# A change to a kernel

A Trainium2 kernel in raw Bass. Each change is traced through the code before it is run; then its result is given, and at the end why.

## The inputs

From the reference program:

~~~python
kernel_name = 'mk_gnn_resnorm_d4_gnn_r8_45e1c8'
~~~

The reference program's inputs, by name, type and shape:

~~~text
x: float32 [6250, 128]
src: int32 [106250]
dst: int32 [106250]
L0_gnn_W: float32 [128, 128]
L0_gnn_att_src: float32 [4, 32]
L0_gnn_att_dst: float32 [4, 32]
L0_gnn_bias: float32 [128]
L1_gnn_W1: float32 [128, 128]
L1_gnn_b1: float32 [128]
L1_gnn_W2: float32 [128, 1]
L1_gnn_b2: float32 [1]
L1_gnn_W4: float32 [128, 128]
L1_gnn_b4: float32 [128]
L2_gnn_Wq: float32 [128, 128]
L2_gnn_Wk: float32 [128, 128]
L2_gnn_Wv: float32 [128, 128]
L2_gnn_W_gcn: float32 [128, 128]
L2_gnn_b_gcn: float32 [128]
L2_gnn_W_lin: float32 [128, 128]
L2_gnn_b_lin: float32 [128]
L3_gnn_eps: float32 []
L3_gnn_W1: float32 [128, 128]
L3_gnn_b1: float32 [128]
L3_gnn_g1: float32 [128]
L3_gnn_be1: float32 [128]
L3_gnn_W2: float32 [128, 128]
L3_gnn_b2: float32 [128]
L3_gnn_g2: float32 [128]
L3_gnn_be2: float32 [128]
~~~

## The kernel

This version passes the check below. Parts that the changes do not touch are left out, as marked.

~~~python
import numpy as np
from contextlib import ExitStack
import concourse.bass as bass
from concourse import mybir
P = 128
N = 6250
E = 106250
D = 128
H = 4
HC = D // H
NB = -(-N // P)
LAST = N - (NB - 1) * P
CB = 7
NCH = NB // CB
# ... lines 15 to 29 left out
WS = D + H + 1
WAB = 2 * D
# ... lines 32 to 40 left out
class Chain:
    def __init__(self, eng, sem):
        self.eng, self.sem, self.n, self.i, self.per = eng, sem, 0, None, 0
# ... lines 44 to 51 left out
    def wait(self):
        self.eng.wait_ge(self.sem, self.n if self.i is None else self.i * self.per + self.n)
    def link(self, ins):
        self.mark(ins)
        self.wait()
def gnn(nc, a, out, table, rel):
    ctx = ExitStack()
    with ctx:
# ... lines 60 to 64 left out
        AB = sb("AB", [P, NB + 1, WAB])
        sums = sb("sums", [P, NB + 1, WS])
# ... lines 67 to 70 left out
        ABf = AB[:, :, :].rearrange("p b c -> p (b c)")
# ... lines 72 to 83 left out
        msg = sb("msg", [P, 2 * BT, WS])
# ... lines 85 to 119 left out
        den = sb("den", [P, CB, H])[:, :, :]
        top = sb("top", [P, 3 * H])
        bound = sb("bound", [P, NB, H])
        own = sb("own", [P, NB, H])
        scal = sb("scal", [P, 12])
        sx = sb("sx", [P, 1])
        bnst = sb("bnst", [P, NFM + 1, 6])
        bnmv = sb("bnmv", [P, 8])
        bank = [ctx.enter_context(nc.psum_tensor(f"bank{i}", [P, 512], F32)) for i in range(8)]
        semaphores = {}
        def sem(phase, name):
            key = f"{phase}_{name}"
            if key not in semaphores:
                semaphores[key] = nc.alloc_semaphore(key)
            return semaphores[key]
        def clear_semaphores():
            nc.clear_and_free_semaphores(list(semaphores.values()))
            semaphores.clear()
            nc.all_engine_barrier()
        def chunk(t, c, of=slice(None)):
            return t[:, bass.ds(c * CB, CB), of]
        def table_rows(l, c):
            return table[l].rearrange("(b p) c -> p b c", p=P)[:, bass.ds(c * CB, CB), :]
        def first_blocks(eng, tile, count):
            return nc.values_load_multi_w_load_instructions(
                blk[0:1, bass.ds(tile, count)], engines=[eng.engine], min_val=0, max_val=NB - 1,
                skip_runtime_bounds_check_because="every dst is below N")[1]
# ... lines 147 to 153 stand in the diff
            seq.wait()
            pass_gate(dve, S)
            for j in range(nb - 1):
                seq.mark(dve.bn_aggr(mv[:, h, j, :], stats[:, h, j, :]))
            seq.wait()
            pass_gate(dve, S)
            dve.bn_aggr(mv[:, h, nb - 1, :], stats[:, h, nb - 1, :]).then_inc(S("var"), 1)
        def root(act, S, m, h, nb):
            act.wait_ge(S("var"), m + 1)
            act.activation(rstd[:, h, 0:nb], mv[:, h, 0:nb, 1], ACT.Sqrt, bias=eps_ln[:, :]).then_inc(S("root"), 1)
        def scale_and_shift(dve, seq, S, m, h, nb, mask):
            r = rstd[:, h, 0:nb]
            dve.wait_ge(S("root"), m + 1)
            seq.link(dve.reciprocal(r, r))
            seq.link(dve.tensor_tensor(r, r, mask, ALU.mult))
            dve.scalar_tensor_tensor(shift[:, h, 0:nb], mv[:, h, 0:nb, 0], -1.0, r, op0=ALU.mult,
                                     op1=ALU.mult).then_inc(S("norm"), 1)
        def apply(act, S, m, h, nb, to, done):
            act.wait_ge(S("norm"), m + 1)
            for j in range(nb):
                act.activation(to(j), tmps[h][:, j:j + 1, :], ACT.Identity, scale=rstd[:, h, j:j + 1],
                               bias=shift[:, h, j:j + 1]).then_inc(S(done), 1)
        def in_turn(eng, step):
            with eng.Fori(0, NCH // 2) as g:
                step(g * 2, 0)
                step(g * 2 + 1, 1)
            step(NCH - 1, 0)
        def in_turn_counted(eng, seq, marks, step):
            with eng.Fori(0, NCH // 2) as g:
                seq.enter(g, 2 * marks)
                step(g * 2, 0)
                step(g * 2 + 1, 1)
                seq.leave(NCH // 2)
            step(NCH - 1, 0)
        def turn_chunk(pe, S, c, h, of, ready, more=0):
            for b, (lo, hi) in enumerate(((0, 4), (4, CB))):
# ... lines 190 to 192 left out
                for j in range(lo, hi):
                    t = pe.transpose(bank[b][:, (j - lo) * P:(j - lo + 1) * P], of[h][:, j, :], ident[:, :])
                t.then_inc(S("turned"), 1)
        def take_chunk(act, S, c, outs):
            act.wait_ge(S("out"), c * outs + 1)
            for b, (lo, hi) in enumerate(((0, 4), (4, CB))):
                act.wait_ge(S("turned"), c * 2 + b + 5)
                act.activation(xTs[:, lo:hi, :], bank[b][:, 0:(hi - lo) * P].rearrange("p (b c) -> p b c", c=P),
                               ACT.Copy).then_inc(S("xT"), 1)
        def prepare():
            def S(name):
                return sem("prep", name)
            dst_t = tmp[:, :, :].bitcast(I32)
            src_t = res[:, :, :].bitcast(I32)
            src_f = AB[:, 0:IC, 0:P]
            to_turn = [relv[:, c, :] for c in range(IC)] + [src_f[:, c, :] for c in range(IC)]
            loads = [(wA[:, 0:D], a["L0_gnn_W"]),
# ... lines 210 to 212 left out
                     (col["b2"][:, :], a["L1_gnn_b2"].partition_broadcast(P)),
                     (row["w2"][:, :], a["L1_gnn_W2"].rearrange("k o -> (k o)").partition_broadcast(P)),
                     (W["q"][:, :], a["L2_gnn_Wq"]), (W["k"][:, :], a["L2_gnn_Wk"]), (W["v"][:, :], a["L2_gnn_Wv"]),
                     (W["gcn"][:, :], a["L2_gnn_W_gcn"]), (W["lin"][:, :], a["L2_gnn_W_lin"]),
                     (W["w1"][:, :], a["L3_gnn_W1"]), (W["w2"][:, :], a["L3_gnn_W2"]),
                     (col["eps"][:, :], a["L3_gnn_eps"].partition_broadcast(P))]
            loads += [(row[r][:, :], a[name].partition_broadcast(P)) for r, name in
                      (("bias", "L0_gnn_bias"), ("b1", "L1_gnn_b1"), ("b4", "L1_gnn_b4"), ("blin", "L2_gnn_b_lin"))]
            loads += [(col[c][:, :], a[name].rearrange("(p o) -> p o", o=1)) for c, name in
                      (("bg", "L2_gnn_b_gcn"), ("lb1", "L3_gnn_b1"), ("g1", "L3_gnn_g1"), ("be1", "L3_gnn_be1"),
                       ("lb2", "L3_gnn_b2"), ("g2", "L3_gnn_g2"), ("be2", "L3_gnn_be2"))]
            with nc.Block() as block:
                @block.sync
                def _(sp):
                    sp.wait_ge(S("filled"), 1)
                    t0 = (IC - 1) * P
                    for v, name in ((dst_t, "dst"), (src_t, "src")):
                        e = a[name]
                        sp.dma_start(v[:, 0:IC - 1, :], e[0:t0 * P].rearrange("(c p e) -> p c e", p=P, e=P)).then_inc(S("idx"), 16)
                        sp.dma_start(v[0:FULL - t0, IC - 1, :], e[t0 * P:FULL * P].rearrange("(p e) -> p e", e=P)).then_inc(S("idx"), 16)
                        sp.dma_start(v[FULL - t0:FULL - t0 + 1, IC - 1, 0:REST],
                                     e[FULL * P:E].rearrange("(p e) -> p e", p=1)).then_inc(S("idx"), 16)
                    sp.dma_start(blk[0:1, BT:BT + FULL], a["dst"][0:FULL * P].rearrange("(t e) -> e t", e=P)[0:1, :],
                                 allow_slow_non_contiguous=True).then_inc(S("first"), 16)
                    sp.dma_start(blk[0:1, BT + FULL:BT + FULL + 1],
# ... lines 238 to 243 stand in the diff
                @block.gpsimd
                def _(pool):
                    seq = Chain(pool, S("pool"))
                    seq.mark(pool.memset(dst_t[:, IC - 1, :], FAR))
                    seq.mark(pool.memset(src_t[:, IC - 1, :], 0))
                    seq.mark(pool.memset(blk[:, :], 0))
                    seq.link(pool.memset(X[:, NB - 1, :], 0.0))
                    pool.sem_inc(S("filled"), 1)
                    seq.mark(pool.memset(ident[:, :], 0.0))
                    seq.mark(pool.memset(hmask[:, :], 1.0))
                    seq.mark(pool.memset(valid[:, :], 1.0))
                    seq.mark(pool.memset(ones[:, :], 1.0))
                    seq.mark(pool.memset(eps_ln[:, :], LN_EPS))
                    seq.mark(pool.iota(node[:, :], pattern=[[P, 2]], base=0, channel_multiplier=1,
                                       allow_small_or_imprecise_dtypes=True))
                    seq.link(pool.iota(iota[:, :], pattern=[[1, 2 * P]], base=0, channel_multiplier=0,
                                       allow_small_or_imprecise_dtypes=True))
                    seq.mark(pool.affine_select(out=ident[:, :], in_=ident[:, :], compare_op=ALU.not_equal, fill=1.0,
                                                base=0, pattern=[[-1, P]], channel_multiplier=1))
                    seq.mark(pool.affine_select(out=valid[:, NB - 1:NB], in_=valid[:, NB - 1:NB], compare_op=ALU.is_ge,
                                                fill=0.0, base=LAST - 1, pattern=[[0, 1]], channel_multiplier=-1))
                    seq.link(pool.affine_select(out=hmask[:, :], in_=hmask[:, :], compare_op=ALU.is_ge, fill=0.0,
                                                base=0, pattern=[[-HC, H]], channel_multiplier=1))
                    seq.link(pool.affine_select(out=hmask[:, :], in_=hmask[:, :], compare_op=ALU.is_ge, fill=0.0,
                                                base=HC - 1, pattern=[[HC, H]], channel_multiplier=-1))
                    pool.sem_inc(S("consts"), 1)
                    seq.mark(pool.memset(sums[:, :, :], 0.0))
                    seq.mark(pool.memset(AB[:, NB, :], 0.0))
                    seq.mark(pool.memset(rows[:, :, 2 * D:2 * D + 1], 1.0))
                    seq.mark(pool.memset(parts[:, NB, :, :], 0.0))
# ... lines 274 to 280 stand in the diff
                    act.wait_ge(S("wt"), 1)
                    act.activation(W["t"][:, :], bank[4][:, 0:P], ACT.Copy).then_inc(S("wt_sb"), 1)
                    act.activation(W["qT"][:, :], bank[4][:, P:2 * P], ACT.Copy).then_inc(S("wt_sb"), 1)
                    act.activation(W["kT"][:, :], bank[4][:, 2 * P:3 * P], ACT.Copy).then_inc(S("wt_sb"), 1)
                    act.activation(W["linT"][:, :], bank[4][:, 3 * P:4 * P], ACT.Copy).then_inc(S("wt_sb"), 1)
                    act.activation(W["w1T"][:, :], bank[5][:, 0:P], ACT.Copy).then_inc(S("wt_sb"), 1)
                    act.activation(W["w2T"][:, :], bank[5][:, P:2 * P], ACT.Copy).then_inc(S("wt_sb"), 1)
                    act.wait_ge(S("wp"), 1)
                    act.activation(wA[:, D:D + 2 * H], bank[6][:, 0:2 * H], ACT.Copy).then_inc(S("act"), 1)
                    act.activation(W["KQ"][:, :], bank[6][:, P:2 * P], ACT.Copy).then_inc(S("act"), 1)
                    act.activation(wG[:, :], bank[6][:, 2 * P:3 * P], ACT.Copy, scale=ALPHA).then_inc(S("act"), 1)
                    act.wait_ge(S("act"), 3)
                @block.tensor
                def _(pe):
                    pe.wait_ge(S("consts"), 1)
                    pe.wait_ge(S("weights"), 1)
                    for b, w in enumerate((wA[:, 0:D], W["q"][:, :], W["k"][:, :], W["lin"][:, :])):
                        pe.transpose(bank[4][:, b * P:(b + 1) * P], w, ident[:, :])
                    pe.transpose(bank[5][:, 0:P], W["w1"][:, :], ident[:, :])
                    pe.transpose(bank[5][:, P:2 * P], W["w2"][:, :], ident[:, :]).then_inc(S("wt"), 1)
                    pe.wait_ge(S("tof"), 1)
                    for j, v in enumerate(to_turn):
                        pe.transpose(bank[j // 4][:, (j % 4) * P:(j % 4 + 1) * P], v, ident[:, :]).then_inc(S("turned"), 1)
                    pe.wait_ge(S("wt_sb"), 6)
                    pe.wait_ge(S("att"), 1)
# ... lines 306 to 310 left out
                def _(dve):
                    seq = Chain(dve, S("dve"))
                    dve.wait_ge(S("idx"), 16 * 6)
                    seq.link(dve.tensor_scalar(firsti[:, :], dst_t[:, :, 0], N - 1, None, op0=ALU.min))
                    seq.link(dve.tensor_scalar(firsti[:, :], firsti[:, :], 7, 7, op0=ALU.logical_shift_right,
                                               op1=ALU.logical_shift_left))
                    seq.link(dve.tensor_copy(firstf[:, :], firsti[:, :]))
                    seq.mark(dve.tensor_copy(src_f, src_t))
                    seq.link(dve.tensor_tensor(relv[:, :, :], dst_t, firstf[:, :].unsqueeze(2).broadcast_to([P, IC, P]),
# ... lines 320 to 326 left out
                    seq.mark(dve.tensor_scalar(att[:, 0:H], hmask[:, :], col["as"][:, :], None, op0=ALU.mult))
                    seq.mark(dve.tensor_scalar(att[:, H:2 * H], hmask[:, :], col["ad"][:, :], None, op0=ALU.mult))
                    seq.link(dve.tensor_scalar(W["gram"][:, :], ones[:, :], col["bg"][:, :], None, op0=ALU.mult))
# ... lines 330 to 335 left out
                    seq.link(dve.scalar_tensor_tensor(row["blin"][:, :], bank[7][:, 0:P], ALPHA, row["blin"][:, :],
                                                      op0=ALU.mult, op1=ALU.add))
        def project():
            def S(name):
                return sem("proj", name)
            with nc.Block() as block:
                @block.tensor
                def _(pe):
                    pe.sem_inc(S("turned"), 1)
                    with pe.Fori(0, NCH) as c:
# ... lines 346 to 360 left out
                def _(act):
                    with act.Fori(0, NCH) as c:
                        act.wait_ge(S("turned"), c * CB + 1)
                        act.activation(res[:, :, :], chunk(X, c), ACT.Copy).then_inc(S("res"), 1)
                        for j in range(CB):
                            act.wait_ge(S("turned"), c * CB + j + 2)
                            act.activation(xT[:, j % 2, :], bank[j % 2][:, 0:P], ACT.Copy).then_inc(S("xT"), 1)
# ... lines 368 to 371 left out
                def _(dve):
                    seq = Chain(dve, S("dve"))
                    dve.sem_inc(S("out_free"), 2)
                    with dve.Fori(0, NCH) as c:
                        for j in range(CB):
                            dve.wait_ge(S("out"), c * CB + j + 1)
                            dve.tensor_copy(AB[:, bass.ds(c * CB + j, 1), 0:D + 2 * H],
                                            bank[2 + j % 2][:, 0:D + 2 * H].unsqueeze(1)).then_inc(S("out_free"), 1)
                    dve.wait_ge(S("out_free"), 2 + NB)
                    a_s, a_d = AB[:, 0:NB, D:D + H], AB[:, 0:NB, D + H:D + 2 * H]
                    dve.tensor_reduce(top[:, 0:H], a_s.rearrange("p b h -> p h b"), axis=AX.X, op=ALU.max).then_inc(S("top"), 1)
                    dve.wait_ge(S("topT"), 1)
                    seq.link(dve.tensor_reduce(top[0:H, H:H + 1], bank[4][0:H, 0:P], axis=AX.X, op=ALU.max))
                    dve.tensor_scalar(top[0:H, 2 * H:3 * H], ident[0:H, 0:H], top[0:H, H:H + 1], None,
                                      op0=ALU.mult).then_inc(S("diag"), 1)
                    seq.link(dve.tensor_tensor(own[:, :, :], a_s, a_d, ALU.add))
                    seq.mark(dve.scalar_tensor_tensor(own[:, :, :], own[:, :, :], SLOPE, own[:, :, :],
                                                      op0=ALU.mult, op1=ALU.max))
                    dve.wait_ge(S("gmax"), 1)
                    seq.link(dve.tensor_tensor(bound[:, :, :], a_d, bank[5][:, 0:H].unsqueeze(1).broadcast_to([P, NB, H]), ALU.add))
                    seq.link(dve.scalar_tensor_tensor(bound[:, :, :], bound[:, :, :], SLOPE, bound[:, :, :],
                                                      op0=ALU.mult, op1=ALU.max))
                    seq.link(dve.scalar_tensor_tensor(AB[:, 0:NB, D + 2 * H:D + 3 * H], bound[:, :, :], -RANGE, own[:, :, :],
                                                      op0=ALU.add, op1=ALU.max))
                    seq.link(dve.tensor_tensor(own[:, :, :], own[:, :, :], AB[:, 0:NB, D + 2 * H:D + 3 * H], ALU.subtract))
                    dve.sem_inc(S("selfz"), 1)
                    rest = AB[:, 0:NB, D + H:D + 3 * H]
                    left = tmp[:, :, :].rearrange("p c d -> p (c d)")[:, 0:NB * 2 * H].rearrange("p (b c) -> p b c", b=NB)
                    for part in range(3):
                        seq.link(dve.tensor_copy(parts[:, 0:NB, part, :], rest))
                        if part < 2:
                            seq.link(dve.tensor_tensor(left, rest, parts[:, 0:NB, part, :], ALU.subtract))
                            rest = left
                @block.sync
                def _(sp):
                    with sp.Fori(0, NCH) as c:
                        sp.wait_ge(S("out_free"), 2 + (c + 1) * CB)
                        sp.dma_start(table_rows(0, c), chunk(AB, c, slice(0, D + H))).then_inc(S("stored"), 16)
                    sp.wait_ge(S("stored"), 16 * NCH)
        def gather_all(pool, l, S, width, taken, before, extra):
# ... lines 412 to 418 left out
            with pool.Fori(1, ITERS) as i:
# ... lines 420 to 430 left out
        def stage_indices(act, S, i, q):
            act.activation(idx[:, q * BT:(q + 1) * BT], srcI[:, bass.ds(i * RT + (q + RB) * BT, BT)],
                           ACT.Copy).then_inc(S("staged"), 1)
# ... lines 434 to 436 left out
        def add_sums(dve, S, tile, k, block, width):
            dve.wait_ge(S("summed"), tile + 1)
            dve.wait_ge(S("added"), tile + 2)
            to = sums[:, bass.ds(block, 2), 0:width]
            dve.tensor_tensor(to, to, bank[4 + k % 2][:, 0:2 * width].rearrange("p (b c) -> p b c", b=2),
                              ALU.add).then_inc(S("added"), 1)
# ... lines 443 to 448 left out
        def load_rel(sp, S):
# ... lines 450 to 453 left out
            with sp.Fori(1, ITERS) as i:
# ... lines 455 to 460 left out
        def mark_edges(dve, S, to, s, q, rounds, b):
# ... lines 462 to 465 left out
            dve.tensor_scalar(to[:, q % 2, b, :], relB[:, q, :], node[:, b:b + 1], None,
# ... lines 467 to 475 left out
        def distance(act, S, t0, k, of, width):
            act.wait_ge(S("hot"), t0 + k + 1)
            act.activation(dist[:, k, 0:width], iota[:, 0:width], ACT.Abs, scale=-1.0,
                           bias=of[:, bass.ds(t0 + k, 1)]).then_inc(S("dist"), 1)
# ... lines 480 to 483 left out
        def sum_zeros(pe, S, width):
            for k in range(BT):
                sum_in_bank(pe, S, k, [ident[:, :]] * 2, iota[:, 0:1].broadcast_to([P, width]), width)
        def add_tile(dve, S, after, k, block, width):
            dve.wait_ge(S("summed"), after + 1)
            dve.wait_ge(S("added"), after + 1)
            to = sums[:, bass.ds(block, 2), 0:width]
            dve.tensor_tensor(to, to, bank[4 + k][:, 0:2 * width].rearrange("p (b c) -> p b c", b=2),
                              ALU.add).then_inc(S("added"), 1)
        def edges0():
            def S(name):
                return sem("e0", name)
            split = parts[:, :, :, :].rearrange("p b s c -> p b (s c)")
            with nc.Block() as block:
# ... lines 498 to 504 left out
                def _(pe):
                    sum_zeros(pe, S, WS)
# ... lines 507 to 509 left out
                    with pe.Fori(0, ITERS) as i:
                        first = first_blocks(pe, i * RT + 3 * BT, RT)
                        for q in range(RB):
# ... lines 513 to 515 left out
                            for k in range(BT):
# ... lines 517 to 519 left out
                                sum_in_bank(pe, S, k, [onehot[:, m + k, b * P:(b + 1) * P] for b in range(2)], msg[:, m + k, :], WS)
                @block.scalar
                def _(act):
# ... lines 523 to 538 left out
                    with act.Fori(0, ITERS) as i:
# ... lines 540 to 543 left out
                def _(dve):
                    dve.sem_inc(S("added"), 1)
                    seq = Chain(dve, S("dve"))
                    def scores(s, q, rounds, step):
                        sc, a_s = score[:, q % 2, :, :], rows[:, q * BT:(q + 1) * BT, D:D + H]
                        of_dst = ofdst[:, :, :]
                        if step == 0:
# ... lines 551 to 553 left out
                            seq.mark(dve.tensor_reduce(of_dst, bank[q % 2][:, 0:BT * 6 * H].rearrange("p (k s c) -> p k c s", k=BT, s=3),
                                                       axis=AX.X, op=ALU.add))
                        if step == 1:
                            seq.wait()
                            dve.wait_ge(S(f"landed{q}"), rounds * 16 * BT)
                            seq.mark(dve.tensor_tensor(sc, a_s, of_dst[:, :, 0:H], ALU.add))
                        if step == 2:
                            seq.wait()
                            seq.mark(dve.scalar_tensor_tensor(sc, sc, SLOPE, sc, op0=ALU.mult, op1=ALU.max))
                        if step == 3:
                            seq.wait()
# ... lines 565 to 570 left out
                    with dve.Fori(0, ITERS) as i:
                        seq.enter(i, 3 * RB)
                        first = first_blocks(dve, i * RT, RT)
                        for q in range(RB):
# ... lines 575 to 577 left out
                            def message(k):
                                if k == 0:
                                    dve.wait_ge(S("weighed"), i * RB + q + 1)
                                w = msg[:, m + k, D:D + H].unsqueeze(2).broadcast_to([P, H, HC])
                                dve.tensor_tensor(msg[:, m + k, 0:D].rearrange("p (h c) -> p h c", h=H),
                                                  rows[:, q * BT + k, 0:D].rearrange("p (h c) -> p h c", h=H), w,
                                                  ALU.mult).then_inc(S("msgs"), 1)
                            scores(*scored, 0)
                            mark_edges(dve, S, onehotTb, *marked, 0)
                            scores(*scored, 1)
                            mark_edges(dve, S, onehotTb, *marked, 1)
                            scores(*scored, 2)
                            for k in range(BT):
                                if k == 1:
                                    scores(*scored, 3)
                                add_tile(dve, S, t0 + k, k, first[q * BT + k], WS)
                                message(k)
                        seq.leave(ITERS)
                    blks = first_blocks(dve, ITERS * RT, BT)
                    for k in range(BT):
                        add_tile(dve, S, ITERS * RT + k, k, blks[k], WS)
        def nodes0():
            def S(name):
                return sem("n0", name)
            PAIRS = -(-CB // 2)
            with nc.Block() as block:
                @block.vector
                def _(dve):
                    seq = Chain(dve, S("dve"))
                    def sums_to_x(c, h):
                        t = tmps[h]
                        acc, w0 = chunk(sums, c, slice(0, D)), chunk(selfw, c)
# ... lines 610 to 637 stand in the diff
                    pe.sem_inc(S("out"), 1)
                    def step(c, h):
                        turn_chunk(pe, S, c, h, ress, "res", 2 * CB)
                        for p in range(PAIRS):
                            pe.wait_ge(S("xT"), c * 2 + p // 2 + 3)
                            pe.wait_ge(S("ab"), c * PAIRS + p + 1)
                            for j in range(2 * p, min(2 * p + 2, CB)):
                                to = bank[2 + p][:, (j % 2) * 2 * D:(j % 2 + 1) * 2 * D]
                                t = pe.matmul(to, xTs[:, j, :], wB[:, :], start=True, stop=True)
                            t.then_inc(S("out"), 1)
                    in_turn(pe, step)
                @block.scalar
                def _(act):
                    act.sem_inc(S("ab"), PAIRS)
                    act.sem_inc(S("xT"), 2)
                    act.sem_inc(S("res"), 2 * CB)
                    def step(c, h):
                        root(act, S, c, h, CB)
                        act.wait_ge(S("turned"), c * 2 + 2)
                        act.wait_ge(S("kept"), c + 1)
# ... lines 658 to 663 stand in the diff
                            act.wait_ge(S("out"), c * PAIRS + p + 2)
                            act.activation(AB[:, bass.ds(c * CB + 2 * p, n), :], bank[2 + p][:, 0:n * 2 * D].rearrange("p (b c) -> p b c", b=n),
                                           ACT.Copy).then_inc(S("ab"), 1)
                    step(0, 0)
                    with act.Fori(0, NCH // 2) as g:
                        for h in (1, 0):
                            step(g * 2 + 2 - h, h)
                            to_AB(g * 2 + 1 - h)
                    to_AB(NCH - 1)
                @block.sync
                def _(sp):
                    with sp.Fori(0, NCH) as c:
                        sp.wait_ge(S("kept"), c + 3)
                        sp.dma_start(table_rows(1, c)[:, :, D:2 * D], chunk(X, c)).then_inc(S("stored"), 16)
                        sp.wait_ge(S("ab"), (c + 2) * PAIRS)
                        sp.dma_start(table_rows(1, c)[:, :, 0:D], chunk(AB, c, slice(0, D))).then_inc(S("stored"), 16)
                    sp.wait_ge(S("stored"), 2 * 16 * NCH)
        def edges1():
            def S(name):
                return sem("e1", name)
            with nc.Block() as block:
                @block.gpsimd
                def _(pool):
                    gather_all(pool, 1, S, 2 * D, S("summed"), BT, True)
                @block.sync
# ... lines 689 to 691 left out
                def _(pe):
# ... lines 693 to 695 left out
                    for q in range(2):
                        spread(pe, S, q, q, blks[q * BT:(q + 1) * BT], onehotT, AB[:, :, 0:D], D)
                    with pe.Fori(0, ITERS) as i:
                        first = first_blocks(pe, i * RT + 3 * BT, RT)
                        for q in range(RB):
                            t0, m = i * RT + q * BT, (q % 2) * BT
                            pe.wait_ge(S("scored"), t0 + BT)
                            spread(pe, S, i * RB + q + 2, q, first[q * BT:(q + 1) * BT], onehotT, AB[:, :, 0:D], D)
# ... lines 704 to 709 left out
                def _(act):
                    def gates_and_onehot(s, q):
                        m = (q % 2) * BT
                        gate = score[:, q % 2, :, 0]
# ... lines 714 to 716 left out
                        act.activation(gate, logit[:, q % 2, :], ACT.Sigmoid, bias=col["b2"][:, :]).then_inc(S("gated"), 1)
                        distance(act, S, s * BT, 2, relF, 2 * P)
                        act.wait_ge(S("gated"), 2 * s + 3)
                        act.activation(minus[:, :], gate, ACT.Copy, scale=-1.0).then_inc(S("gated"), 1)
# ... lines 721 to 724 left out
                        for k in range(BT):
                            act.wait_ge(S("dist"), s * BT + k + 1)
                            act.activation(onehot[:, m + k, :], dist[:, k, :], ACT.Relu, scale=minus[:, k:k + 1],
                                           bias=gate[:, k:k + 1]).then_inc(S("hot"), 1)
# ... lines 729 to 731 left out
                    with act.Fori(0, ITERS) as i:
# ... lines 733 to 736 left out
                def _(dve):
# ... lines 738 to 744 left out
                    def logit_of(s, q, k):
                        if k == 0:
                            seq.wait()
# ... lines 748 to 750 left out
                        dve.scalar_tensor_tensor(d, d, 0.0, row["w2"][:, :], op0=ALU.max, op1=ALU.mult,
                                                 accum_out=logit[:, q % 2, k:k + 1]).then_inc(S("scored"), 1)
                    dve.tensor_tensor(AB[:, 0:NB, 0:D], AB[:, 0:NB, 0:D], row["b1"][:, :].unsqueeze(1).broadcast_to([P, NB, D]),
                                      ALU.add).then_inc(S("b1"), 1)
# ... lines 755 to 760 left out
                    with dve.Fori(0, ITERS) as i:
                        seq.enter(i, RB)
                        first = first_blocks(dve, i * RT, RT)
                        for q in range(RB):
                            t0, s, qn = i * RT + q * BT, i * RB + q + 1, (q + 1) % RB
                            marked = s + 1, (q + 2) % RB, i + (1 if q + 2 < RB else 2)
                            def add(k):
                                add_tile(dve, S, t0 + k, k, first[q * BT + k], D + 1)
                            add(0)
                            mark_edges(dve, S, onehotT, *marked, 0)
                            add(1)
                            mark_edges(dve, S, onehotT, *marked, 1)
                            difference(s, qn, i + (1 if q + 1 < RB else 2))
                            add(2)
                            logit_of(s, qn, 0)
                            logit_of(s, qn, 1)
                            add(3)
# ... lines 778 to 783 left out
        def nodes1():
            def S(name):
                return sem("n1", name)
            with nc.Block() as block:
                @block.vector
                def _(dve):
# ... lines 790 to 792 left out
                    seq.link(dve.reciprocal(dinv[:, :], dinv[:, :]))
                    def sums_to_x(c, h):
                        t = tmps[h]
                        dve.wait_ge(S("res"), (c + 1) * CB)
                        seq.link(dve.scalar_tensor_tensor(t, chunk(sums, c, slice(D, D + 1)).broadcast_to([P, CB, D]), 1.0, chunk(X, c),
                                                          op0=ALU.add, op1=ALU.mult))
                        dve.tensor_tensor(t, t, chunk(sums, c, slice(0, D)), ALU.subtract).then_inc(S("sums_used"), 1)
                        dve.wait_ge(S("sums_used"), c + 1)
                        dve.wait_ge(S("times_degree"), c + 1)
                        seq.link(dve.tensor_tensor(t, t, chunk(AB, c, slice(D, 2 * D)), ALU.add))
                        moments(dve, seq, S, h, CB)
                        scale_and_shift(dve, seq, S, c, h, CB, valid[:, bass.ds(c * CB, CB)])
                    in_turn_counted(dve, seq, 2 + 2 * CB - 1 + 2, sums_to_x)
                @block.gpsimd
                def _(pool):
                    pool.sem_inc(S("kept"), 2)
                    def times_degree(c):
                        r4 = chunk(AB, c, slice(D, 2 * D))
                        pool.tensor_tensor(r4, r4, row["b4"][:, :].unsqueeze(1).broadcast_to([P, CB, D]), ALU.add).then_inc(S("b4"), 1)
                        pool.wait_ge(S("b4"), c + 1)
                        pool.tensor_tensor(r4, r4, degree[:, bass.ds(c * CB, CB)].unsqueeze(2).broadcast_to([P, CB, D]),
                                           ALU.mult).then_inc(S("times_degree"), 1)
                    def keep(c, h):
                        pool.wait_ge(S("res"), (c + 3) * CB)
                        pool.tensor_copy(chunk(X, c), ress[h]).then_inc(S("kept"), 1)
                    times_degree(0)
                    with pool.Fori(0, NCH // 2) as g:
                        for h in range(2):
                            times_degree(g * 2 + h + 1)
                            keep(g * 2 + h, h)
                    keep(NCH - 1, 0)
                    pool.wait_ge(S("kept"), NCH + 2)
                @block.tensor
                def _(pe):
                    zero = iota[:, 0:1].broadcast_to([P, P])
# ... lines 828 to 830 left out
                    def step(c, h):
                        for j in range(CB):
                            pe.wait_ge(S("res"), (c + 2) * CB + j + 1)
                            pe.matmul(bank[6][:, 0:P], ress[h][:, j, :], ress[h][:, j, :], start=False, stop=False, skip_group_check=True)
                            t = pe.matmul(bank[7][:, 0:1], ress[h][:, j, :], ones[:, 0:1], start=False, stop=False, skip_group_check=True)
                        t.then_inc(S("gram_used"), 1)
                    in_turn(pe, step)
# ... lines 838 to 841 left out
                def _(act):
# ... lines 843 to 845 left out
                    def step(c, h):
                        root(act, S, c, h, CB)
                        act.wait_ge(S("gram_used"), c + 1)
                        act.wait_ge(S("kept"), c + 1)
                        pass_gate(act, S)
                        apply(act, S, c, h, CB, lambda j: ress[h][:, j:j + 1, :], "res")
                        act.wait_ge(S("sums_used"), c + 1)
                        act.activation(chunk(sums, c), zeros(CB, WS), ACT.Copy).then_inc(S("cleared"), 1)
                        for j in range(CB):
                            act.wait_ge(S("res"), (c + 2) * CB + j + 1)
                            act.activation(AB[:, bass.ds(c * CB + j, 1), D:2 * D], ress[h][:, j:j + 1, :], ACT.Copy,
                                           scale=dinv[:, bass.ds(c * CB + j, 1)]).then_inc(S("scaled"), 1)
                    in_turn(act, step)
                @block.sync
                def _(sp):
                    with sp.Fori(0, NCH) as c:
                        sp.wait_ge(S("scaled"), (c + 1) * CB)
                        sp.dma_start(table_rows(2, c), chunk(AB, c, slice(D, 2 * D))).then_inc(S("stored"), 16)
                    sp.wait_ge(S("stored"), 16 * NCH)
        def plain_edge_loops(S, l, before, beside):
            def loop(name, eng, body):
# ... lines 867 to 871 left out
                if beside:
                    with eng.Fori(0, NB) as i:
                        body(i, lambda q: beside(name, eng, i, q))
                with eng.Fori(NB if beside else 0, ITERS) as i:
# ... lines 876 to 910 left out
        def edges2():
            def S(name):
                return sem("e2", name)
# ... lines 914 to 929 left out
            def mix_act(act):
                act.activation(W["gram"][:, :], bank[6][:, 0:P], ACT.Copy).then_inc(S("gram_sb"), 1)
                act.activation(sx[:, :], bank[7][:, 0:1], ACT.Copy).then_inc(S("gram_sb"), 1)
                act.wait_ge(S("squares"), 2)
                act.activation(W["gv"][:, :], bank[0][:, 2 * P:3 * P], ACT.Copy).then_inc(S("gv"), 1)
# ... lines 935 to 937 left out
                act.activation(W["gv"][:, :], bank[4][:, 0:P], ACT.Copy).then_inc(S("attnT_sb"), 1)
                act.wait_ge(S("wx"), 1)
                act.activation(wX[:, 0:D], bank[5][:, 0:P], ACT.Copy, scale=BETA * (1 - ALPHA)).then_inc(S("wX"), 1)
            def mix_dve(dve):
                seq = Chain(dve, S("dve"))
                seq.mark(dve.scalar_tensor_tensor(wX[:, D:2 * D], W["linT"][:, :], (1 - BETA) * (1 - ALPHA), ident[:, :],
                                                  op0=ALU.mult, op1=ALU.add))
                dve.wait_ge(S("gw"), 1)
                for b, k in enumerate("qk"):
                    dve.scalar_tensor_tensor(tmp[:, b, :], bank[0][:, b * P:(b + 1) * P], 1.0, W[k][:, :], op0=ALU.mult,
                                             op1=ALU.mult, accum_out=scal[:, b:b + 1]).then_inc(S("squares"), 1)
                dve.wait_ge(S("roots"), 1)
                seq.link(dve.scalar_tensor_tensor(scal[:, 4:5], scal[:, 2:3], float(D), scal[:, 3:4], op0=ALU.mult, op1=ALU.mult))
                seq.link(dve.reciprocal(scal[:, 5:6], scal[:, 4:5]))
                dve.wait_ge(S("u"), 1)
                seq.mark(dve.tensor_scalar(wX[:, 2 * D:2 * D + 1], bank[1][:, 0:1], scal[:, 5:6], None, op0=ALU.mult))
                dve.wait_ge(S("kv"), 1)
                seq.link(dve.scalar_tensor_tensor(W["t"][:, :], bank[3][:, 0:P], scal[:, 5:6], W["v"][:, :],
                                                  op0=ALU.mult, op1=ALU.add))
# ... lines 957 to 961 left out
            def terms_in_x(name, eng, b, q):
                if name == "act":
                    if q == 0:
                        eng.wait_ge(S("turned"), b + 1)
                        eng.activation(res[:, 0:1, :], X[:, bass.ds(b, 1), :], ACT.Copy).then_inc(S("res"), 1)
                    if q == 1:
                        eng.wait_ge(S("turned"), b + 2)
                        eng.activation(xT[:, 0, :], bank[0][:, 0:P], ACT.Copy).then_inc(S("xT"), 1)
                    if q == 2:
                        eng.wait_ge(S("out"), b + 1)
                        eng.activation(AB[:, bass.ds(b, 1), 0:D], bank[1][:, D:2 * D].unsqueeze(1), ACT.Copy).then_inc(S("lin"), 1)
# ... lines 973 to 983 left out
                if name == "dve" and q == 3:
                    eng.wait_ge(S("lin"), b + 1)
                    eng.tensor_scalar(scal[:, 6:7], bank[1][:, 2 * D:2 * D + 1], 1.0, None, op0=ALU.add).then_inc(S("scale"), 1)
# ... lines 987 to 989 left out
                    to = AB[:, bass.ds(b, 1), 0:D]
                    eng.scalar_tensor_tensor(to, bank[1][:, 0:D].unsqueeze(1), scal[:, 7:8], to, op0=ALU.mult,
                                             op1=ALU.add).then_inc(S("combined"), 1)
            plain_edge_loops(S, 2, before, terms_in_x)
        def nodes2():
            def S(name):
                return sem("n2", name)
            HALVES = ((0, 4), (4, CB))
            with nc.Block() as block:
                @block.vector
                def _(dve):
                    seq = Chain(dve, S("dve"))
                    def gcn_input(c, h):
                        dve.wait_ge(S("turned"), c * 2 + 2)
                        dve.tensor_tensor(ress[h], chunk(sums, c, slice(0, D)), chunk(AB, c, slice(D, 2 * D)),
                                          ALU.add).then_inc(S("gcn_in"), 1)
                    def add_gcn(c, h):
                        dve.wait_ge(S("res"), (c + 1) * CB)
                        for b, (lo, hi) in enumerate(HALVES):
# ... lines 1009 to 1011 left out
                            for j in range(lo, hi):
                                seq.mark(dve.scalar_tensor_tensor(
                                    tmps[h][:, j:j + 1, :], bank[2 + 2 * h + b][:, (j - lo) * D:(j - lo + 1) * D].unsqueeze(1),
                                    dinv[:, bass.ds(c * CB + j, 1)], AB[:, bass.ds(c * CB + j, 1), 0:D], op0=ALU.mult, op1=ALU.add))
                        seq.wait()
                        dve.sem_inc(S("out_used"), 1)
                        moments(dve, seq, S, h, CB)
                    def step(c, h, more):
                        add_gcn(c, h)
                        if more:
                            gcn_input(c + 2, h)
                        scale_and_shift(dve, seq, S, c, h, CB, valid[:, bass.ds(c * CB, CB)])
                    gcn_input(0, 0)
                    gcn_input(1, 1)
                    with dve.Fori(0, (NCH - 3) // 2) as g:
# ... lines 1027 to 1034 left out
                def _(pool):
                    with pool.Fori(0, NCH) as c:
                        pool.wait_ge(S("gcn_in"), c + 1)
                        pool.tensor_copy(chunk(sums, c), zeros(CB, WS)).then_inc(S("cleared"), 1)
                    pool.wait_ge(S("cleared"), NCH)
                @block.tensor
                def _(pe):
                    pe.sem_inc(S("turned"), 4)
                    pe.sem_inc(S("out"), 1)
                    def step(c, h):
                        pe.wait_ge(S("gcn_in"), c + 1)
                        pass_gate(pe, S)
                        turn_chunk(pe, S, c, h, ress, None)
                        pe.wait_ge(S("out_used"), c + 1)
                        pass_gate(pe, S)
                        for b, (lo, hi) in enumerate(HALVES):
                            pe.wait_ge(S("xT"), c * 2 + b + 3)
                            for j in range(lo, hi):
                                t = pe.matmul(bank[2 + 2 * h + b][:, (j - lo) * D:(j - lo + 1) * D], xTs[:, j, :], wG[:, :],
                                              start=True, stop=True)
                            t.then_inc(S("out"), 1)
                    in_turn(pe, step)
                @block.scalar
                def _(act):
# ... lines 1059 to 1066 left out
                    with act.Fori(0, (NCH - 3) // 2) as g:
# ... lines 1068 to 1075 left out
                def _(sp):
                    with sp.Fori(0, NCH) as c:
                        sp.wait_ge(S("res"), (c + 3) * CB)
                        sp.dma_start(table_rows(3, c), chunk(X, c)).then_inc(S("stored"), 16)
# ... lines 1080 to 1082 left out
        def nodes3():
            def S(name):
                return sem("n3", name)
            def products(eng, step):
                with eng.Fori(0, NFM // 2) as g:
# ... lines 1088 to 1092 left out
            with nc.Block() as block:
                @block.vector
                def _(dve):
                    seq = Chain(dve, S("dve"))
                    def batch_stats(layer):
                        def step(m, width, b):
                            dve.wait_ge(S("y" + layer), 2 + m + 1)
                            dve.bn_stats(bnst[:, bass.ds(m, 1), :].rearrange("p o c -> p (o c)"),
                                         HT[1][:, bass.ds(m * FM, width)]).then_inc(S("st" + layer), 1)
# ... lines 1102 to 1105 left out
                        seq.link(dve.reciprocal(bnmv[:, 3:4], bnmv[:, 2:3]))
                        seq.link(dve.tensor_tensor(bnmv[:, 4:5], bnmv[:, 3:4], col["g" + layer][:, :], ALU.mult))
                        seq.link(dve.tensor_tensor(bnmv[:, 6:7], bnmv[:, 0:1], bnmv[:, 4:5], ALU.mult))
                        dve.tensor_tensor(bnmv[:, 5:6], col["be" + layer][:, :], bnmv[:, 6:7], ALU.subtract).then_inc(S("bn" + layer), 1)
                    seq.link(dve.tensor_scalar(col["eps"][:, :], col["eps"][:, :], 1.0, None, op0=ALU.add))
                    def own_and_sums(c, h):
                        dve.wait_ge(S("turned"), c * 2 + 2)
                        dve.scalar_tensor_tensor(ress[h], chunk(X, c), col["eps"][:, :], chunk(sums, c, slice(0, D)),
                                                 op0=ALU.mult, op1=ALU.add).then_inc(S("h"), 1)
                    in_turn(dve, own_and_sums)
                    batch_stats("1")
                    batch_stats("2")
                    def to_x(c, h):
                        dve.wait_ge(S("done"), (c + 1) * CB)
                        for b, (lo, hi) in enumerate(HALVES):
# ... lines 1121 to 1123 left out
                            seq.mark(dve.tensor_tensor(tmps[h][:, lo:hi, :], X[:, bass.ds(c * CB + lo, hi - lo), :],
                                                       bank[4 * h + b][:, 0:(hi - lo) * P].rearrange("p (k f) -> p k f", f=P), ALU.add))
                        seq.wait()
# ... lines 1127 to 1129 left out
                    in_turn_counted(dve, seq, 2 + 2 * CB - 1 + 2, to_x)
                @block.tensor
                def _(pe):
# ... lines 1133 to 1137 left out
                    in_turn(pe, turn_input)
                    def product(layer, w):
                        def step(m, width, b):
                            if layer == "2":
                                pe.wait_ge(S("relu1"), m + 1)
                            pe.wait_ge(S("y" + layer), m + 1)
                            pe.matmul(bank[2 + b][:, 0:width], w[:, :], HT[0][:, bass.ds(m * FM, width)],
                                      start=True, stop=True).then_inc(S("p" + layer), 1)
# ... lines 1146 to 1157 left out
                    in_turn(pe, turn_back)
                @block.scalar
                def _(act):
# ... lines 1161 to 1165 left out
                    def take_input(c, h):
                        for b, (lo, hi) in enumerate(HALVES):
                            act.wait_ge(S("turned"), c * 2 + b + 5)
                            act.activation(HT[0][:, bass.ds((c * CB + lo) * P, (hi - lo) * P)], bank[b][:, 0:(hi - lo) * P],
                                           ACT.Copy).then_inc(S("xT"), 1)
                    in_turn(act, take_input)
                    def product(layer):
                        def step(m, width, b):
                            act.wait_ge(S("p" + layer), m + 1)
                            act.activation(HT[1][:, bass.ds(m * FM, width)], bank[2 + b][:, 0:width], ACT.Identity,
                                           bias=col["lb" + layer][:, :]).then_inc(S("y" + layer), 1)
# ... lines 1177 to 1197 left out
                    with act.Fori(0, (NCH - 3) // 2) as g:
# ... lines 1199 to 1206 left out
                def _(sp):
                    whole = out[0:(NB - 1) * P].rearrange("(b p) c -> p b c", p=P)
                    with sp.Fori(0, NCH - 1) as c:
                        sp.wait_ge(S("done"), (c + 3) * CB)
                        sp.dma_start(whole[:, bass.ds(c * CB, CB), :], chunk(X, c)).then_inc(S("wrote"), 16)
# ... lines 1212 to 1245 left out
~~~

## The check

Each version is built for the chip and then run in the instruction-level simulator with its race detector on. The run must end, and the outputs must be finite and agree with the reference within bounds. A version can fail by a data race, a semaphore race, a deadlock, NaN or inf, wrong values, a read of memory that it has not written, or a refusal by the build. The simulator fills memory that was never written with NaN and refuses most reads of bytes that still belong to an earlier tile.

## Change 1, to the kernel above

~~~diff
--- before.py
+++ after.py
@@ -147,7 +147,9 @@
         def zeros(k, width):
             return iota[:, 0:1].unsqueeze(2).broadcast_to([P, k, width])
         def pass_gate(eng, S):
-            eng.sem_inc(S("gate" + str(eng.engine)[-4:]), 1)
+            name = {nc.vector.engine: "dve_gate", nc.gpsimd.engine: "pool_gate", nc.scalar.engine: "act_gate",
+                    nc.tensor.engine: "pe_gate"}[eng.engine]
+            eng.sem_inc(S(name), 1)
         def moments(dve, seq, S, h, nb):
             for j in range(nb):
                 seq.mark(dve.bn_stats(stats[:, h, j, :], tmps[h][:, j, :]))
@@ -238,6 +240,8 @@
                                  a["dst"][FULL * P:FULL * P + 1].rearrange("(p e) -> p e", p=1)).then_inc(S("first"), 16)
                     sp.dma_start(X[:, 0:NB - 1, :], a["x"][0:(NB - 1) * P].rearrange("(b p) c -> p b c", p=P)).then_inc(S("x"), 16)
                     sp.dma_start(X[0:LAST, NB - 1, :], a["x"][(NB - 1) * P:N]).then_inc(S("x"), 16)
+                    for to, of in loads[1::2]:
+                        sp.dma_start(to, of).then_inc(S("w"), 16)
                     sp.wait_ge(S("relb"), 1)
                     sp.dma_start(rel.rearrange("(c p e) -> p c e", p=P, e=P), relb[:, :, :]).then_inc(S("x"), 16)
                     sp.wait_ge(S("x"), 48)
@@ -274,7 +278,7 @@
                     seq.link(pool.memset(msg[:, :, WS - 1:WS], 1.0))
                 @block.scalar
                 def _(act):
-                    for to, of in loads:
+                    for to, of in loads[0::2]:
                         act.dma_start(to, of).then_inc(S("w"), 16)
                     act.wait_ge(S("w"), 16 * len(loads))
                     act.sem_inc(S("weights"), 1)
@@ -610,28 +614,34 @@
                         dve.wait_ge(S("res"), (c + 1) * CB)
                         seq.mark(dve.tensor_tensor(den, chunk(sums, c, slice(D, D + H)), w0, ALU.add))
                         for_heads = t.rearrange("p b (h c) -> p b h c", h=H)
-                        seq.link(dve.tensor_tensor(for_heads, chunk(AB, c, slice(0, D)).rearrange("p b (h c) -> p b h c", h=H),
-                                                   w0.unsqueeze(3).broadcast_to([P, CB, H, HC]), ALU.mult))
+                        dve.wait_ge(S("own_part"), c + 1)
+                        seq.link(dve.tensor_tensor(t, chunk(AB, c, slice(0, D)), acc, ALU.add))
                         seq.mark(dve.reciprocal(den, den))
-                        seq.link(dve.tensor_tensor(t, t, acc, ALU.add))
                         dve.tensor_copy(degree[:, bass.ds(c * CB, CB)].unsqueeze(2), chunk(sums, c, slice(WS - 1, WS))).then_inc(S("sums_used"), 1)
+                        seq.wait()
                         seq.link(dve.tensor_tensor(for_heads, for_heads, den.unsqueeze(3).broadcast_to([P, CB, H, HC]), ALU.mult))
                         seq.link(dve.tensor_tensor(t, t, row["bias"][:, :].unsqueeze(1).broadcast_to([P, CB, D]), ALU.add))
                         seq.link(dve.scalar_tensor_tensor(t, t, 0.0, chunk(X, c), op0=ALU.max, op1=ALU.add))
                         moments(dve, seq, S, h, CB)
                         scale_and_shift(dve, seq, S, c, h, CB, valid[:, bass.ds(c * CB, CB)])
-                    in_turn_counted(dve, seq, 7 + 2 * CB - 1 + 2, sums_to_x)
+                    in_turn_counted(dve, seq, 6 + 2 * CB - 1 + 2, sums_to_x)
                 @block.gpsimd
                 def _(pool):
                     pool.sem_inc(S("kept"), 2)
-                    def step(c, h):
-                        pool.wait_ge(S("sums_used"), c + 1)
-                        pool.tensor_copy(chunk(sums, c), zeros(CB, WS)).then_inc(S("cleared"), 1)
+                    def own_part(c):
+                        xw = chunk(AB, c, slice(0, D)).rearrange("p b (h c) -> p b h c", h=H)
+                        pool.tensor_tensor(xw, xw, chunk(selfw, c).unsqueeze(3).broadcast_to([P, CB, H, HC]),
+                                           ALU.mult).then_inc(S("own_part"), 1)
+                    def keep(c, h):
                         pool.wait_ge(S("res"), (c + 3) * CB)
                         pool.tensor_copy(chunk(X, c), ress[h]).then_inc(S("kept"), 1)
-                    in_turn(pool, step)
+                    own_part(0)
+                    with pool.Fori(0, NCH // 2) as g:
+                        for h in range(2):
+                            own_part(g * 2 + h + 1)
+                            keep(g * 2 + h, h)
+                    keep(NCH - 1, 0)
                     pool.wait_ge(S("kept"), NCH + 2)
-                    pool.wait_ge(S("cleared"), NCH)
                 @block.tensor
                 def _(pe):
                     pe.sem_inc(S("turned"), 4)
@@ -658,6 +668,8 @@
                         pass_gate(act, S)
                         apply(act, S, c, h, CB, lambda j: ress[h][:, j:j + 1, :], "res")
                         take_chunk(act, S, c, PAIRS)
+                        act.wait_ge(S("sums_used"), c + 1)
+                        act.activation(chunk(sums, c), zeros(CB, WS), ACT.Copy).then_inc(S("cleared"), 1)
                     def to_AB(c):
                         for p in range(PAIRS):
                             n = min(2, CB - 2 * p)
~~~

### Trace

1. The diff, hunk by hunk.
   - `pass_gate`: the gate semaphore's name now comes from a dict keyed by engine, no longer from a slice of a string.
   - `prepare`, SP: adds `loads[1::2]` as DMAs that increment `S("w")` by 16.
   - `prepare`, ACT: keeps `loads[0::2]`; its wait stays at `16 * len(loads)`.
   - `nodes0`, DVE: `sums_to_x` loses the product AB·w0, gains a wait on `own_part`, adds AB to `acc`, and its marks go from 7 to 6.
   - `nodes0`, Pool: clearing `sums` goes; `own_part` (in place on AB columns 0:D) and `keep` come; the waits on `sums_used` and the final `cleared` go.
   - `nodes0`, ACT: after `take_chunk`, waits on `sums_used` and clears the chunk of `sums`.

2. `pass_gate`. Can two engines get one name, or one engine none? The keys are the vector, gpsimd, scalar and tensor engines. Printed callers pass `dve`, `act` and `pe`, so all are found. Each semaphore is incremented by one engine and no printed line waits on it. `.engine` was already read from these objects. Hashing that value as a dict key is the only new demand; no printed line speaks against it.

3. The split loads. The indices [0::2] and [1::2] cover the list once each, so `w` ends at exactly 16·len(loads). Could the ACT wait pass early by a mix of the two queues? The Trainium skill's DMA page warns that two DMAs sharing a semaphore make partial counts meaningless, and that only the full increment means landed data. Here the threshold is the sum of all increments, so every DMA must have landed. `act.sem_inc(S("weights"), 1)` follows that wait, and PE waits on `weights` before its transposes.

4. Could the SP loads stall? SP issues them after `filled`, which Pool gives without waiting on anything printed. They stand before `sp.wait_ge(S("relb"), 1)`, so issue needs nothing from DVE. Targets are unchanged, and starting after `filled` only adds order. Both SP and ACT issue plain DMAs, so the move is legal. Whether a left-out DVE line waits on `w` directly cannot be seen.

5. Sizes for `nodes0`: N = 6250, NB = 49, CB = 7, NCH = 7, PAIRS = 4. In `in_turn`, g runs 0..2, then `step(6, 0)`.

6. Pool by hand: own_part(0); g=0: own_part(1), keep(0,0), own_part(2), keep(1,1); g=1: own_part(3), keep(2,0), own_part(4), keep(3,1); g=2: own_part(5), keep(4,0), own_part(6), keep(5,1); then keep(6,0). Seven parts and seven keeps result. `kept` ends at 2 + 7 = 9 = NCH + 2, which meets the last wait.

7. Is there a cycle? DVE chunk c waits `own_part` ≥ c+1. Pool reaches own_part(c) after keep(c-2), which waits `res` ≥ (c+1)·7. With ACT's initial 14, that means the applies of ACT steps 0..c-2 are done. DVE chunk c itself first waits `res` ≥ (c+1)·7, the same point. For c=2: res ≥ 21 needs ACT step 0, which needs DVE chunk 0, which needs own_part(0), issued first. For c=6: keep(4) needs ACT step 4, and that needs DVE chunk 4 and own_part(4), both earlier. ACT step c waits `kept` ≥ c+1, so keep(c-2): for c=6, kept ≥ 7 means five keeps, 0..4. Pool gets there without DVE chunk 6. No cycle.

8. AB bytes. Pool reads and writes chunk c, columns 0:D. DVE reads after `dve.wait_ge(S("own_part"), c + 1)`; the increment is on the Pool instruction itself. ACT overwrites the chunk in `to_AB(c)`. Could ACT precede Pool or the DVE read? `to_AB(c)` follows `step(c, ·)`, whose `root` waits `var` ≥ c+1. DVE gives `var` after the AB+acc add was linked, and that add waited on Pool. So the order is closed through three engines. Pool running ahead touches chunk c+1 while `to_AB(c)` writes chunk c, which is disjoint. The SP store reads after `ab` ≥ (c+2)·4, after `to_AB(c)`.

9. Does each chunk get multiplied exactly once? Yes, by the list in step 6. DVE now forms (AB·w0) + acc, as before, then multiplies by 1/den. `selfw` is only read by Pool and DVE in the printed lines; its definition is left out. Pool reads it no later than the DVE of the same chunk, so a later overwrite of chunk c by ACT is ordered as in step 8.

10. DVE chain. Marks: den add 1, `t` add 2 (link), reciprocal 3, `for_heads` 4, bias 5, relu 6. That is 6, matching `6 + 2 * CB - 1 + 2` with 13 from `moments` and 2 from `scale_and_shift`: 21. The link on `t` waits for the count including the den add, so reciprocal reads finished `den`. The added `seq.wait()` stands between reciprocal and the multiply, covering both `den` and `t`. The uncounted `tensor_copy` writes only `degree`. `t` is overwritten after `res` ≥ (c+1)·7, so apply(c-2), its last reader, is done.

11. Clearing `sums` on ACT. Are all DVE reads of the chunk over? The den read and the `acc` read are both complete at the link before `tensor_copy`; that last reader carries `sums_used`. ACT waits `sums_used` ≥ c+1, then writes. DVE gives it before `var`, so ACT cannot hang on it. Seven increments meet the last wait of 7. The write is 7·133 elements per partition from a step-0 view of `iota` column 0, the zero; `nodes1` uses the identical ACT form. It is legal: both sides are SBUF.

12. The removed waits. Pool's `sums_used` wait moved with the clearing. Pool's final `cleared` wait has no successor: does the last clear finish before `edges1` adds into `sums`? It is followed on ACT by `to_AB(6)`, whose `ab` brings the count to 4 + 28 = 32. SP's last wait is `ab` ≥ 8·4 = 32, then on the stores. The Trainium skill states that ScalarE's queue is strict FIFO, and that engine-attached increments fire on completion, though FIFO issue alone is not quoted as completion order. `clear_semaphores` holds an `nc.all_engine_barrier()`; where it is called is left out. `edges1`'s adds come after the block ends. This place is the thinnest.

13. Pool operands: all in SBUF, partition start 0, three free dims as the former DVE operation had; GpSimd `tensor_tensor` is already used in `nodes1`. `own_part(c)` and `own_part(c+1)` touch different chunks, so core skew on Pool does no harm; `keep` reads `ress` behind `res`.

14. Weighing. No certain fault was found: counts match, no cycle exists, and values are equal up to rounding. The riskiest new access is Pool's in-place product on AB, closed by `dve.wait_ge(S("own_part"), c + 1)` and the `var` chain to `to_AB`. The remainder is the unwaited final `cleared`, which would be a data race if nothing else ordered it. The forecast is a pass.

Verdict before the run: it passes the check (chance of passing: 86 in 100).

### Result

The version passed the check.

## Why change 1 passed

A near version failed with a data race:

~~~text
RaceCondition: Single-core race (core 0)
READ(den) without proper synchronization with prior op WRITE(den) which is DVE instruction #3015, but this READ is only synchronized with DVE instructions through #3014.
Prior Instruction I-2084 : DVE Reciprocal wait:S[n0_dve]>=R[DVE_tmp_2081] out=[dt.float32@den_set:[[28, 128], [1, 28]]] in=[dt.float32@den_set:[[28, 128], [1, 28]]]  update:S[n0_dve]++1
Current Instruction I-2094 : DVE TensorTensor out=[dt.float32@tmp_set:[[896, 128], [1, 896]]] in=[dt.float32@tmp_set:[[896, 128], [1, 896]], dt.float32@den_set:[[28, 128], [1, 28], [0, 32]]] op=AluOpType.mult  update:S[n0_dve]++1
~~~

From that version to this one:

~~~diff
--- before.py
+++ after.py
@@ -619,4 +619,5 @@
                         seq.mark(dve.reciprocal(den, den))
                         dve.tensor_copy(degree[:, bass.ds(c * CB, CB)].unsqueeze(2), chunk(sums, c, slice(WS - 1, WS))).then_inc(S("sums_used"), 1)
+                        seq.wait()
                         seq.link(dve.tensor_tensor(for_heads, for_heads, den.unsqueeze(3).broadcast_to([P, CB, H, HC]), ALU.mult))
                         seq.link(dve.tensor_tensor(t, t, row["bias"][:, :].unsqueeze(1).broadcast_to([P, CB, D]), ALU.add))
~~~

The place most likely to break is `den`. `seq.mark(dve.reciprocal(den, den))` only counts its instruction. The `tensor_copy` into `degree` follows and is not in the chain, and then the multiply of `for_heads` by `den.unsqueeze(3)` reads `den`. The earlier link on the AB + `acc` add was met before the reciprocal was issued, so it does not cover it.

The added `seq.wait()` stands between them. The near version lacks exactly that line. Its message names the pair: the Reciprocal I-2084 is "DVE instruction #3015", while the TensorTensor I-2094 is "only synchronized with DVE instructions through #3014". In the passing version the multiply waits for the chain count that includes the reciprocal.

The deciding rule comes from the message: issue order on DVE alone does not count as synchronization. The Trainium skill's VectorE page agrees that a same-engine read after write needs a wait, yet also reports that one intervening DVE op removed the stale read in its measured cases. The `tensor_copy` is such an op, so harm on a chip from the missing line is not run.

The other new access, Pool's in-place product on AB, is held by `dve.wait_ge(S("own_part"), c + 1)`; ACT's clearing of `sums` is held by `act.wait_ge(S("sums_used"), c + 1)`.

The trace in hindsight. The forecast was right, and step 10 decides it: "The added `seq.wait()` stands between reciprocal and the multiply, covering both `den` and `t`". Step 14 names the Pool product as the riskiest access, while the near run failed on `den`.

Step 4 is false in "which Pool gives without waiting on anything printed": `seq.link(pool.memset(X[:, NB - 1, :], 0.0))` waits on Pool's own chain of four memsets before `filled`. Nothing it concludes depends on that.

Step 8 is false in "Pool running ahead touches chunk c+1 while `to_AB(c)` writes chunk c": for c up to 5, `step(c + 1, ·)` precedes `to_AB(c)` and its `var` wait needs own_part(c+1) finished, so Pool can only be at chunk c+2 or c+3, which is still disjoint. Step 9 is false in "Pool reads it no later than the DVE of the same chunk": the den add reads `w0` before `dve.wait_ge(S("own_part"), c + 1)`, so Pool may read `selfw` after it; the `var` chain still orders Pool's read before a later ACT write.

The counts of 21 chain marks, `kept` 9 and `ab` 32 recount correctly. Step 12 left open the removed final wait on `cleared`; the run reported no race there, in the simulator only. Steps 2, 4, 9 and 12 touch left-out lines.

To carry over. When a change reorders a chain of VectorE instructions, check for each operand that a wait that covers its producer, directly or through another engine, or an explicit drain stands before its reader; a marked producer followed by an unchained instruction is not yet waited for.
